# A change to a kernel

A Trainium2 kernel in raw Bass. Each change is traced through the code before it is run; then its result is given, and at the end why.

## The inputs

From the reference program:

~~~python
kernel_name = 'mk_dlrm_tower_d1_rec_r8_f8fbd5'
~~~

The reference program's inputs, by name, type and shape:

~~~text
r_dense_x: float32 [512, 128]
ids: int32 [512, 26]
tbl_0: float32 [1000, 128]
tbl_1: float32 [1250, 128]
tbl_2: float32 [12500, 128]
tbl_3: float32 [125000, 128]
tbl_4: float32 [1250, 128]
tbl_5: float32 [1000, 128]
tbl_6: float32 [1250, 128]
tbl_7: float32 [1250, 128]
tbl_8: float32 [1000, 128]
tbl_9: float32 [12500, 128]
tbl_10: float32 [1250, 128]
tbl_11: float32 [12500, 128]
tbl_12: float32 [1000, 128]
tbl_13: float32 [12500, 128]
tbl_14: float32 [12500, 128]
tbl_15: float32 [1000, 128]
tbl_16: float32 [12500, 128]
tbl_17: float32 [12500, 128]
tbl_18: float32 [12500, 128]
tbl_19: float32 [1000, 128]
tbl_20: float32 [1250, 128]
tbl_21: float32 [1000, 128]
tbl_22: float32 [1250, 128]
tbl_23: float32 [1250, 128]
tbl_24: float32 [1000, 128]
tbl_25: float32 [1250, 128]
W_top1: float32 [479, 512]
b_top1: float32 [512]
W_top2: float32 [512, 256]
b_top2: float32 [256]
W_top3: float32 [256, 1]
~~~

## The kernel

This version passes the check below.

~~~python
from contextlib import ExitStack
import concourse.bass as bass
from concourse import mybir
F32 = mybir.dt.float32
BF16 = mybir.dt.bfloat16
F16 = mybir.dt.float16
I32 = mybir.dt.int32
ALU = mybir.AluOpType
ACT = mybir.ActivationFunctionType
P = 128
B, D = 512, 128
FIELDS = 26
VECS = FIELDS + 1
QUAD = 32
TILES = B // P
PICKED = [0, 5, 8, 12]
SMALL = 1000
ROWS_EACH = 8
SP_ROWS = SMALL // ROWS_EACH
PARTS = 3
GATHERED = [f for f in range(FIELDS) if f not in PICKED]
K = len(PICKED)
ORDER = PICKED + [FIELDS] + GATHERED
EARLY = 16
E_BLOCKS = [list(range(k, min(k + 4, EARLY))) for k in range(K, EARLY, 4)]
L_BLOCKS = [list(range(k, min(k + 4, VECS))) for k in range(EARLY, VECS, 4)]
BLOCKS = E_BLOCKS + L_BLOCKS
NE, NB = len(E_BLOCKS), len(BLOCKS)
FIELD_CUT = ORDER[EARLY]
GROUP = P // QUAD
GROUPS = P // GROUP
HOLDS = QUAD // EARLY
E_STEPS = EARLY // (GROUP * HOLDS)
L_STEPS = (VECS - EARLY + GROUP - 1) // GROUP
STEPS = E_STEPS + L_STEPS
FILL = 16
HALVES = GROUPS // FILL
FILLS = 2 * HALVES
N1, N2 = 512, 256
C1, C2 = N1 // P, N2 // P
def build(nc, x, ids, picked_ids, picked_tables, tables, w1_pairs, w1_dense, b1, w2, b2, w3, out):
    x_v = x.rearrange("(p t) d -> p t d", t=TILES)
    ids_v = ids.rearrange("(p t) f -> p t f", t=TILES)
    with ExitStack() as ctx:
        def sb(name, shape, dt=F32):
            return ctx.enter_context(nc.sbuf_tensor(name, shape, dt))
        def pb(name, shape):
            return ctx.enter_context(nc.psum_tensor(name, shape, F32))
        def sem(name):
            return ctx.enter_context(nc.semaphore(name))
        row_no = sb("row_no", [P, ROWS_EACH])
        ids_all = sb("ids_all", [P, 2, B], I32)
        ids_f = sb("ids_f", [P, 2, B], F16)
        hot = sb("hot", [P, 2, ROWS_EACH, B], BF16)
        tbl = sb("tbl", [P, 2, ROWS_EACH, D])
        rest = sb("rest", [P, 2, ROWS_EACH, D])
        part = sb("part", [P, 2, PARTS, ROWS_EACH, D], BF16)
        found = sb("found", [D, K, B])
        ident = sb("ident", [P, P])
        idx = sb("idx", [P, FIELDS], I32)
        rows = sb("rows", [P, VECS - K, D])
        xt = sb("xt", [D, P, QUAD])
        zt = sb("zt", [P, STEPS, P])
        w1p_sb = sb("w1p_sb", [P, STEPS, N1])
        w1d_sb = sb("w1d_sb", [P, N1])
        w2_sb = sb("w2_sb", [P, C1, N2])
        w3_sb = sb("w3_sb", [P, C2])
        b1_sb = sb("b1_sb", [P, C1])
        b2_sb = sb("b2_sb", [P, C2])
        h1 = sb("h1", [P, C1, P])
        h2 = sb("h2", [P, C2, P])
        y_sb = sb("y_sb", [P, TILES])
        tp = pb("tp", [P, 2, 4, P])
        gram = pb("gram", [P, 2, FILL, 64])
        ps1 = pb("ps1", [P, C1, P])
        ps2 = pb("ps2", [P, 4, P])
        s_sp = sem("sp_cleared")
        s_pool = sem("pool_cleared")
        s_zero = sem("ident_zeroed")
        s_ident = sem("ident_ready")
        s_no = sem("row_no_ready")
        s_pad = sem("pads_zeroed")
        s_ids = [sem(f"picked_ids_in_{i}") for i in range(2)]
        s_tbl = [sem(f"picked_table_in_{i}") for i in range(2)]
        s_idf = sem("ids_converted")
        s_hi = sem("part_0_ready")
        s_rest = sem("rest_ready")
        s_mid = sem("part_1_ready")
        s_lo = sem("part_2_ready")
        s_hot = sem("one_hot_ready")
        s_look = sem("looked_up")
        s_found = sem("found_copied")
        s_idx = [sem("idx_low_in"), sem("idx_high_in")]
        s_dense = sem("dense_in")
        s_rows = [sem(f"rows_in_{k}") for k in range(NB)]
        s_w1 = sem("w1_in")
        s_w2 = sem("w2_in")
        s_tr = [sem(f"transposed_{k}") for k in range(NB)]
        s_xt = sem("xt_blocks_ready")
        s_xp = sem("xt_picked_ready")
        s_gram = sem("gram_ready")
        s_za = sem("z_copied_act")
        s_zv = sem("z_copied_dve")
        s_l1 = sem("layer1_ready")
        s_h1 = sem("h1_ready")
        s_l2 = sem("layer2_ready")
        s_ua = sem("upper_z_copied_act")
        s_uv = sem("upper_z_copied_dve")
        s_h2 = sem("h2_ready")
        s_l3 = sem("layer3_ready")
        s_y = sem("y_ready")
        s_out = sem("out_written")
        block = ctx.enter_context(nc.Block())
        gathers = [16 * sum(ORDER[p] < FIELDS for p in blk) for blk in BLOCKS]
        def z_copies(eng, copy, t, f, samples, upper, done):
            b0 = GROUP * FILL * (f % HALVES)
            early = f < HALVES
            cols = EARLY if early else GROUP * L_STEPS
            steps = slice(0, E_STEPS) if early else slice(E_STEPS, STEPS)
            for half in (1, 0) if early else (0,):
                height = EARLY if early and half == 0 else QUAD
                if early and half == 0:
                    eng.wait_ge(upper, HALVES * t + (f + 1))
                for s in samples:
                    for q in range(GROUP):
                        first = s * cols + GROUP * half + q
                        last = copy(
                            zt[QUAD * q:QUAD * q + height, steps,
                               b0 + s:b0 + GROUP * FILL:GROUP].rearrange("p j g -> p g j"),
                            gram[QUAD * s:QUAD * s + height, f % 2, :,
                                 first:(s + 1) * cols:GROUP * HOLDS if early else GROUP])
                if half == 1:
                    last.then_inc(upper, 1)
            last.then_inc(done, 1)
        @block.sync
        def _(sp):
            def early_loads(t):
                sp.dma_start(idx[:, 0:FIELD_CUT], ids_v[:, bass.ds(t, 1), 0:FIELD_CUT]).then_inc(s_idx[0], 16)
                sp.dma_start(rows[:, 0, :], x_v[:, bass.ds(t, 1), :]).then_inc(s_dense, 16)
            def late_loads(t):
                sp.dma_start(idx[:, FIELD_CUT:], ids_v[:, bass.ds(t, 1), FIELD_CUT:]).then_inc(s_idx[1], 16)
            early_loads(0)
            late_loads(0)
            for k in range(K):
                if k >= 2:
                    sp.wait_ge(s_hot, k - 1)
                sp.dma_start(ids_all[:, k % 2, :],
                             picked_ids[k:k + 1, :].to_broadcast([P, B])).then_inc(s_ids[k % 2], 16)
                if k >= 2:
                    sp.wait_ge(s_rest, k - 1)
                sp.dma_start(tbl[0:SP_ROWS, k % 2],
                             picked_tables[k].rearrange("(p c) d -> p c d", c=ROWS_EACH)).then_inc(s_tbl[k % 2], 16)
            sp.dma_start(w1p_sb[:, :, :], w1_pairs).then_inc(s_w1, 16)
            sp.dma_start(w1d_sb[:, :], w1_dense).then_inc(s_w1, 16)
            sp.dma_start(w2_sb[:, :, :], w2.rearrange("(c p) n -> p c n", p=P)).then_inc(s_w2, 16)
            sp.dma_start(w3_sb[:, :], w3).then_inc(s_w2, 16)
            sp.dma_start(b1_sb[:, :], b1).then_inc(s_w2, 16)
            sp.dma_start(b2_sb[:, :], b2).then_inc(s_w2, 16)
            with sp.Fori(1, TILES) as t:
                for k in range(NE):
                    sp.wait_ge(s_tr[k], t + 1)
                sp.sem_inc(s_sp, 1)
                early_loads(t)
                for k in range(NE, NB):
                    sp.wait_ge(s_tr[k], t + 1)
                sp.sem_inc(s_sp, 1)
                late_loads(t)
            sp.wait_ge(s_y, TILES + 1)
            sp.dma_start(out.rearrange("(p t) o -> p (t o)", t=TILES), y_sb[:, :]).then_inc(s_out, 16)
            sp.wait_ge(s_out, 16)
        @block.gpsimd
        def _(pool):
            pool.iota(row_no[:, :], [[1, ROWS_EACH]], base=0, channel_multiplier=ROWS_EACH,
                      allow_small_or_imprecise_dtypes=True).then_inc(s_no, 1)
            pool.memset(ident[:, :], 0.0).then_inc(s_zero, 1)
            pool.wait_ge(s_zero, 1)
            pool.affine_select(out=ident[:, :], in_=ident[:, :], compare_op=ALU.not_equal, fill=1.0,
                               base=0, pattern=[[-1, P]], channel_multiplier=1).then_inc(s_ident, 1)
            with pool.Fori(0, TILES) as t:
                for k, blk in enumerate(BLOCKS):
                    if k in (0, NE):
                        pool.wait_ge(s_idx[k // NE], 16 * t + 16)
                        for m in (range(NE) if k == 0 else range(NE, NB)):
                            pool.wait_ge(s_tr[m], t + 1)
                        pool.sem_inc(s_pool, 1)
                    for p in blk:
                        f = ORDER[p]
                        if f < FIELDS:
                            pool.indirect_dma_start(
                                rows[:, p - K, :], None, tables[f][:, :],
                                bass.IndirectOffsetOnAxis(ap=idx[:, f:f + 1], axis=0),
                            ).then_inc(s_rows[k], 16)
        @block.scalar
        def _(act):
            def copy(dst, src):
                return act.activation(dst, src, ACT.Copy)
            act.sem_inc(s_za, 1)
            act.sem_inc(s_h1, 1)
            act.sem_inc(s_y, 1)
            for k in range(K):
                i = k % 2
                act.wait_ge(s_ids[i], 16 * (k // 2 + 1))
                copy(ids_f[:, i, :], ids_all[:, i, :]).then_inc(s_idf, 1)
                act.wait_ge(s_tbl[i], 16 * (k // 2 + 1))
                if k >= 2:
                    act.wait_ge(s_look, k - 1)
                copy(part[0:SP_ROWS, i, 0], tbl[0:SP_ROWS, i]).then_inc(s_hi, 1)
                act.wait_ge(s_rest, k + 1)
                copy(part[0:SP_ROWS, i, 1], rest[0:SP_ROWS, i]).then_inc(s_mid, 1)
                if k >= 1:
                    act.wait_ge(s_look, k)
                    copy(found[:, k - 1, :], gram[:, (k - 1) % 2, 0:8, :].rearrange("d a b -> d (a b)")).then_inc(s_found, 1)
            act.wait_ge(s_look, K)
            copy(found[:, K - 1, :], gram[:, (K - 1) % 2, 0:8, :].rearrange("d a b -> d (a b)")).then_inc(s_found, 1)
            act.wait_ge(s_found, K)
            act.wait_ge(s_w2, 64)
            with act.Fori(0, TILES) as t:
                act.wait_ge(s_gram, FILLS * t + 1)
                for half in range(HOLDS):
                    last = copy(xt[:, :, half * EARLY:half * EARLY + K].rearrange("d b k -> d k b"),
                                found[:, :, bass.ds(t * P, P)])
                last.then_inc(s_xp, 1)
                act.wait_ge(s_l1, t + 1)
                for f in range(FILLS):
                    act.wait_ge(s_gram, FILLS * t + (f + 2))
                    z_copies(act, copy, t, f, (0, 1), s_ua, s_za)
                act.wait_ge(s_l1, t + 2)
                for c in range(C1):
                    act.activation(h1[:, c, :], ps1[:, c, :], ACT.Relu, bias=b1_sb[:, c:c + 1]).then_inc(s_h1, 1)
                act.wait_ge(s_l2, t + 1)
                for c in range(C2):
                    act.activation(h2[:, c, :], ps2[:, c, :], ACT.Relu, bias=b2_sb[:, c:c + 1]).then_inc(s_h2, 1)
                act.wait_ge(s_l3, t + 1)
                copy(y_sb[:, bass.ds(t, 1)], ps2[:, C2, 0:1]).then_inc(s_y, 1)
        @block.vector
        def _(dve):
            dve.sem_inc(s_xt, 1)
            dve.sem_inc(s_zv, 1)
            dve.memset(xt[:, :, VECS:VECS + 1], 0.0).then_inc(s_pad, 1)
            dve.wait_ge(s_no, 1)
            for k in range(K):
                i = k % 2
                dve.wait_ge(s_idf, k + 1)
                if k >= 2:
                    dve.wait_ge(s_look, k - 1)
                for c in range(ROWS_EACH):
                    last = dve.tensor_scalar(hot[0:SP_ROWS, i, c, :], ids_f[0:SP_ROWS, i, :],
                                             row_no[0:SP_ROWS, c:c + 1], None, ALU.is_equal)
                last.then_inc(s_hot, 1)
                dve.wait_ge(s_hi, k + 1)
                dve.tensor_tensor(rest[0:SP_ROWS, i], tbl[0:SP_ROWS, i], part[0:SP_ROWS, i, 0],
                                  ALU.subtract).then_inc(s_rest, 1)
                dve.wait_ge(s_mid, k + 1)
                dve.tensor_tensor(part[0:SP_ROWS, i, 2], rest[0:SP_ROWS, i], part[0:SP_ROWS, i, 1],
                                  ALU.subtract).then_inc(s_lo, 1)
            with dve.Fori(0, TILES) as t:
                def xt_block(k):
                    dve.wait_ge(s_tr[k], t + 2)
                    blk = BLOCKS[k]
                    src = tp[:, k % 2, 0:len(blk), :].rearrange("d f b -> d b f")
                    if k < NE:
                        dst = xt[:, :, :].rearrange("d b (r v) -> d b r v", r=HOLDS)[:, :, :, blk[0]:blk[-1] + 1]
                        src = src.unsqueeze(2).broadcast_to([D, P, HOLDS, len(blk)])
                    else:
                        dst = xt[:, :, blk[0]:blk[-1] + 1]
                    dve.tensor_copy(dst, src).then_inc(s_xt, 1)
                def z_fill(f):
                    dve.wait_ge(s_gram, FILLS * t + (f + 2))
                    z_copies(dve, dve.tensor_copy, t, f, (2, 3), s_uv, s_zv)
                dve.wait_ge(s_gram, FILLS * t + 1)
                for k in range(NE):
                    xt_block(k)
                dve.wait_ge(s_l1, t + 1)
                for f in range(HALVES):
                    z_fill(f)
                for k in range(NE, NB):
                    xt_block(k)
                for f in range(HALVES, FILLS):
                    z_fill(f)
        @block.tensor
        def _(pe):
            for k in range(NB):
                pe.sem_inc(s_tr[k], 1)
            pe.sem_inc(s_gram, 1)
            pe.sem_inc(s_l1, 1)
            for k in range(K):
                i = k % 2
                pe.wait_ge(s_hot, k + 1)
                if k >= 2:
                    pe.wait_ge(s_found, k - 1)
                for n, ready in enumerate((s_hi, s_mid, s_lo)):
                    pe.wait_ge(ready, k + 1)
                    for c in range(ROWS_EACH):
                        last = pe.matmul(gram[:, i, 0:8, :].rearrange("d a b -> d (a b)"),
                                         part[0:SP_ROWS, i, n, c, :], hot[0:SP_ROWS, i, c, :],
                                         start=n == 0 and c == 0, stop=n == PARTS - 1 and c == ROWS_EACH - 1)
                last.then_inc(s_look, 1)
            pe.wait_ge(s_ident, 1)
            pe.wait_ge(s_found, K)
            pe.wait_ge(s_pad, 1)
            pe.wait_ge(s_w1, 32)
            pe.wait_ge(s_w2, 64)
            with pe.Fori(0, TILES) as t:
                def transposes(k):
                    if k == 0:
                        pe.wait_ge(s_dense, 16 * t + 16)
                    pe.wait_ge(s_rows[k], gathers[k] * t + gathers[k])
                    pe.wait_ge(s_xt, NB * t + (1 if k < 2 else k))
                    for i, p in enumerate(BLOCKS[k]):
                        last = pe.transpose(tp[:, k % 2, i, :], rows[:, p - K, :], ident[:, :])
                    last.then_inc(s_tr[k], 1)
                def products(f):
                    prev = FILLS * t + (1 if f < 2 else f)
                    pe.wait_ge(s_za, prev)
                    pe.wait_ge(s_zv, prev)
                    v0, v1 = (0, EARLY) if f < HALVES else (EARLY, EARLY + GROUP * L_STEPS)
                    for g in range(FILL):
                        b0 = ((f % HALVES) * FILL + g) * GROUP
                        last = pe.matmul(
                            gram[:, f % 2, g, 0:GROUP * (v1 - v0)].rearrange("p (s v) -> p s v", s=GROUP),
                            xt[:, b0:b0 + GROUP, :].rearrange("d s v -> d (s v)"),
                            xt[:, b0:b0 + GROUP, v0:v1], start=True, stop=True)
                    last.then_inc(s_gram, 1)
                def layer1(steps, first):
                    for c in range(C1):
                        if first:
                            pe.matmul(ps1[:, c, :], w1d_sb[:, c * P:(c + 1) * P], xt[:, :, K],
                                      start=c == 0, stop=False, skip_group_check=True)
                        for j in steps:
                            last = pe.matmul(ps1[:, c, :], w1p_sb[:, j, c * P:(c + 1) * P], zt[:, j, :],
                                             start=False, stop=j == STEPS - 1, skip_group_check=True)
                    return last
                for k in range(NE):
                    transposes(k)
                pe.wait_ge(s_xt, NB * t + (NE + 1))
                pe.wait_ge(s_xp, t + 1)
                for f in range(HALVES):
                    products(f)
                for k in range(NE, NB):
                    transposes(k)
                pe.wait_ge(s_h1, C1 * t + 1)
                pe.wait_ge(s_za, FILLS * t + (HALVES + 1))
                pe.wait_ge(s_zv, FILLS * t + (HALVES + 1))
                layer1(range(E_STEPS), True)
                pe.wait_ge(s_xt, NB * t + (NB + 1))
                for f in range(HALVES, FILLS):
                    products(f)
                pe.wait_ge(s_za, FILLS * t + (FILLS + 1))
                pe.wait_ge(s_zv, FILLS * t + (FILLS + 1))
                layer1(range(E_STEPS, STEPS), False).then_inc(s_l1, 1)
                pe.wait_ge(s_h1, C1 * t + (C1 + 1))
                pe.wait_ge(s_y, t + 1)
                for c in range(C2):
                    for j in range(C1):
                        last = pe.matmul(ps2[:, c, :], w2_sb[:, j, c * P:(c + 1) * P], h1[:, j, :],
                                         start=j == 0, stop=j == C1 - 1)
                last.then_inc(s_l2, 1)
                pe.wait_ge(s_h2, C2 * t + C2)
                for c in range(C2):
                    last = pe.matmul(ps2[:, C2, 0:1], h2[:, c, :], w3_sb[:, c:c + 1], start=c == 0, stop=c == C2 - 1)
                last.then_inc(s_l3, 1)
def pair_rows():
    row = {}
    for i in range(VECS):
        for j in range(i + 1, VECS):
            row[i, j] = len(row)
    nothing = VECS * (VECS - 1) // 2 + D
    out = [[nothing] * STEPS for _ in range(P)]
    for q in range(GROUP):
        for r in range(QUAD):
            for j in range(STEPS):
                if j < E_STEPS:
                    a, b = r % EARLY, GROUP * (HOLDS * j + r // EARLY) + q
                else:
                    a, b = r, EARLY + GROUP * (j - E_STEPS) + q
                if a < b < VECS:
                    out[QUAD * q + r][j] = row[min(ORDER[a], ORDER[b]), max(ORDER[a], ORDER[b])]
    return out
def kernel(**inputs):
    import numpy as np
    import concourse.bacc as bacc
    from concourse.bass_utils import run_bass_kernel_spmd as run
    nc = bacc.Bacc("TRN2", target_bir_lowering=False, num_devices=1)
    arrays = {}
    def give(name, a):
        arrays[name] = np.ascontiguousarray(a)
        return nc.dram_tensor(name, a.shape, mybir.dt.from_np(arrays[name].dtype), kind="ExternalInput").ap()
    w1 = np.asarray(inputs["W_top1"])
    padded = np.concatenate([w1, np.zeros((1, N1), w1.dtype)])
    ids = np.asarray(inputs["ids"])
    args = [
        give("x", inputs["r_dense_x"]), give("ids", ids),
        give("picked_ids", ids.reshape(P, TILES, FIELDS)[:, :, PICKED].transpose(2, 1, 0).reshape(K, B)),
        give("picked_tables", np.stack([np.asarray(inputs[f"tbl_{f}"]) for f in PICKED])),
        {f: give(f"tbl_{f}", inputs[f"tbl_{f}"]) for f in GATHERED},
        give("w1_pairs", padded[np.array(pair_rows())]),
        give("w1_dense", w1[-D:]),
        give("b1", np.asarray(inputs["b_top1"]).reshape(C1, P).T),
        give("w2", inputs["W_top2"]),
        give("b2", np.asarray(inputs["b_top2"]).reshape(C2, P).T),
        give("w3", np.asarray(inputs["W_top3"]).reshape(C2, P).T),
    ]
    out = nc.dram_tensor("y", (B, 1), F32, kind="ExternalOutput").ap()
    build(nc, *args, out)
    return run(nc, [arrays], core_ids=[0]).results[0]["y"]
~~~

## The check

Each version is built for the chip and then run in the instruction-level simulator with its race detector on. The run must end, and the outputs must be finite and agree with the reference within bounds. A version can fail by a data race, a semaphore race, a deadlock, NaN or inf, wrong values, a read of memory that it has not written, or a refusal by the build. The simulator fills memory that was never written with NaN and refuses most reads of bytes that still belong to an earlier tile. The race detector takes semaphore waits and drains, with what follows from them, as order. Queue order serves between TensorE's matmuls and transposes, except in the row-tile case below; on another engine it does not order a compute instruction's write after an earlier compute instruction's read, whatever the distance. It also counts as data races, when nothing orders them, two engines on one PSUM bank and 32-partition quadrant, reads included; two matmuls from different row tiles of one tiling mode into one bank and quadrant; and two Pool instructions in which different Q7 cores both read or both write the same 16 partitions, the cores being counted from each operand's start partition. A wait on an engine's compute instruction covers its earlier compute instructions. Most reads of SBUF or PSUM bytes last written under another tensor's name are refused, padding included.

## Change 1, to the kernel above

~~~diff
--- before.py
+++ after.py
@@ -21,25 +21,22 @@
 GATHERED = [f for f in range(FIELDS) if f not in PICKED]
 K = len(PICKED)
 ORDER = PICKED + [FIELDS] + GATHERED
-EARLY = 16
-E_BLOCKS = [list(range(k, min(k + 4, EARLY))) for k in range(K, EARLY, 4)]
-L_BLOCKS = [list(range(k, min(k + 4, VECS))) for k in range(EARLY, VECS, 4)]
-BLOCKS = E_BLOCKS + L_BLOCKS
-NE, NB = len(E_BLOCKS), len(BLOCKS)
-FIELD_CUT = ORDER[EARLY]
+AHEAD = K + 1
+BLOCKS = [list(range(k, min(k + 4, VECS))) for k in range(AHEAD, VECS, 4)]
+NB = len(BLOCKS)
+LOW = NB // 2
+FIELD_CUT = ORDER[BLOCKS[LOW][0]]
 GROUP = P // QUAD
 GROUPS = P // GROUP
-HOLDS = QUAD // EARLY
-E_STEPS = EARLY // (GROUP * HOLDS)
-L_STEPS = (VECS - EARLY + GROUP - 1) // GROUP
-STEPS = E_STEPS + L_STEPS
-FILL = 16
-HALVES = GROUPS // FILL
-FILLS = 2 * HALVES
+STEPS = (VECS + GROUP - 1) // GROUP
+COLS = STEPS * GROUP
+SPARE = QUAD - VECS
+XROWS = GROUP * SPARE * STEPS
+FILL = 8
+FILLS = GROUPS // FILL
 N1, N2 = 512, 256
 C1, C2 = N1 // P, N2 // P
-def build(nc, x, ids, picked_ids, picked_tables, tables, w1_pairs, w1_dense, b1, w2, b2, w3, out):
-    x_v = x.rearrange("(p t) d -> p t d", t=TILES)
+def build(nc, x_t, ids, picked_ids, picked_tables, tables, w1, b1, w2, b2, w3, out):
     ids_v = ids.rearrange("(p t) f -> p t f", t=TILES)
     with ExitStack() as ctx:
         def sb(name, shape, dt=F32):
@@ -55,14 +52,13 @@
         tbl = sb("tbl", [P, 2, ROWS_EACH, D])
         rest = sb("rest", [P, 2, ROWS_EACH, D])
         part = sb("part", [P, 2, PARTS, ROWS_EACH, D], BF16)
-        found = sb("found", [D, K, B])
+        found = sb("found", [D, AHEAD, B])
         ident = sb("ident", [P, P])
         idx = sb("idx", [P, FIELDS], I32)
-        rows = sb("rows", [P, VECS - K, D])
+        rows = sb("rows", [P, VECS - AHEAD, D])
         xt = sb("xt", [D, P, QUAD])
         zt = sb("zt", [P, STEPS, P])
-        w1p_sb = sb("w1p_sb", [P, STEPS, N1])
-        w1d_sb = sb("w1d_sb", [P, N1])
+        w1_sb = sb("w1_sb", [P, STEPS, N1])
         w2_sb = sb("w2_sb", [P, C1, N2])
         w3_sb = sb("w3_sb", [P, C2])
         b1_sb = sb("b1_sb", [P, C1])
@@ -71,7 +67,7 @@
         h2 = sb("h2", [P, C2, P])
         y_sb = sb("y_sb", [P, TILES])
         tp = pb("tp", [P, 2, 4, P])
-        gram = pb("gram", [P, 2, FILL, 64])
+        gram = pb("gram", [P, 2, FILL, P])
         ps1 = pb("ps1", [P, C1, P])
         ps2 = pb("ps2", [P, 4, P])
         s_sp = sem("sp_cleared")
@@ -92,6 +88,7 @@
         s_found = sem("found_copied")
         s_idx = [sem("idx_low_in"), sem("idx_high_in")]
         s_dense = sem("dense_in")
+        s_spare = sem("spare_rows_in")
         s_rows = [sem(f"rows_in_{k}") for k in range(NB)]
         s_w1 = sem("w1_in")
         s_w2 = sem("w2_in")
@@ -104,43 +101,34 @@
         s_l1 = sem("layer1_ready")
         s_h1 = sem("h1_ready")
         s_l2 = sem("layer2_ready")
-        s_ua = sem("upper_z_copied_act")
-        s_uv = sem("upper_z_copied_dve")
         s_h2 = sem("h2_ready")
         s_l3 = sem("layer3_ready")
         s_y = sem("y_ready")
         s_out = sem("out_written")
         block = ctx.enter_context(nc.Block())
-        gathers = [16 * sum(ORDER[p] < FIELDS for p in blk) for blk in BLOCKS]
-        def z_copies(eng, copy, t, f, samples, upper, done):
-            b0 = GROUP * FILL * (f % HALVES)
-            early = f < HALVES
-            cols = EARLY if early else GROUP * L_STEPS
-            steps = slice(0, E_STEPS) if early else slice(E_STEPS, STEPS)
-            for half in (1, 0) if early else (0,):
-                height = EARLY if early and half == 0 else QUAD
-                if early and half == 0:
-                    eng.wait_ge(upper, HALVES * t + (f + 1))
-                for s in samples:
-                    for q in range(GROUP):
-                        first = s * cols + GROUP * half + q
-                        last = copy(
-                            zt[QUAD * q:QUAD * q + height, steps,
-                               b0 + s:b0 + GROUP * FILL:GROUP].rearrange("p j g -> p g j"),
-                            gram[QUAD * s:QUAD * s + height, f % 2, :,
-                                 first:(s + 1) * cols:GROUP * HOLDS if early else GROUP])
-                if half == 1:
-                    last.then_inc(upper, 1)
+        gathers = [16 * len(blk) for blk in BLOCKS]
+        def z_copies(copy, f, samples, done):
+            b0 = GROUP * FILL * f
+            for s in samples:
+                for q in range(GROUP):
+                    last = copy(
+                        zt[QUAD * q:QUAD * q + VECS, :, b0 + s:b0 + GROUP * FILL:GROUP].rearrange("p j g -> p g j"),
+                        gram[QUAD * s:QUAD * s + VECS, f % 2, :, s * COLS + q:(s + 1) * COLS:GROUP])
             last.then_inc(done, 1)
         @block.sync
         def _(sp):
-            def early_loads(t):
+            def low_ids(t):
                 sp.dma_start(idx[:, 0:FIELD_CUT], ids_v[:, bass.ds(t, 1), 0:FIELD_CUT]).then_inc(s_idx[0], 16)
-                sp.dma_start(rows[:, 0, :], x_v[:, bass.ds(t, 1), :]).then_inc(s_dense, 16)
-            def late_loads(t):
+            def high_ids(t):
                 sp.dma_start(idx[:, FIELD_CUT:], ids_v[:, bass.ds(t, 1), FIELD_CUT:]).then_inc(s_idx[1], 16)
-            early_loads(0)
-            late_loads(0)
+            def spare_rows(t):
+                for q in range(GROUP):
+                    n = SPARE * STEPS
+                    sp.dma_start(zt[QUAD * q + VECS:QUAD * (q + 1), :, :],
+                                 x_t[n * q:n * (q + 1), bass.ds(t, 1), :].rearrange("(i j) t b -> i (j t) b", j=STEPS)
+                                 ).then_inc(s_spare, 16)
+            low_ids(0)
+            high_ids(0)
             for k in range(K):
                 if k >= 2:
                     sp.wait_ge(s_hot, k - 1)
@@ -150,22 +138,26 @@
                     sp.wait_ge(s_rest, k - 1)
                 sp.dma_start(tbl[0:SP_ROWS, k % 2],
                              picked_tables[k].rearrange("(p c) d -> p c d", c=ROWS_EACH)).then_inc(s_tbl[k % 2], 16)
-            sp.dma_start(w1p_sb[:, :, :], w1_pairs).then_inc(s_w1, 16)
-            sp.dma_start(w1d_sb[:, :], w1_dense).then_inc(s_w1, 16)
+            sp.dma_start(found[:, K, :], x_t[0:D].rearrange("d t b -> d (t b)")).then_inc(s_dense, 16)
+            sp.dma_start(w1_sb[:, :, :], w1).then_inc(s_w1, 16)
+            spare_rows(0)
             sp.dma_start(w2_sb[:, :, :], w2.rearrange("(c p) n -> p c n", p=P)).then_inc(s_w2, 16)
             sp.dma_start(w3_sb[:, :], w3).then_inc(s_w2, 16)
             sp.dma_start(b1_sb[:, :], b1).then_inc(s_w2, 16)
             sp.dma_start(b2_sb[:, :], b2).then_inc(s_w2, 16)
             with sp.Fori(1, TILES) as t:
-                for k in range(NE):
+                for k in range(LOW):
                     sp.wait_ge(s_tr[k], t + 1)
                 sp.sem_inc(s_sp, 1)
-                early_loads(t)
-                for k in range(NE, NB):
+                low_ids(t)
+                for k in range(LOW, NB):
                     sp.wait_ge(s_tr[k], t + 1)
                 sp.sem_inc(s_sp, 1)
-                late_loads(t)
-            sp.wait_ge(s_y, TILES + 1)
+                high_ids(t)
+                sp.wait_ge(s_l1, t)
+                sp.sem_inc(s_sp, 1)
+                spare_rows(t)
+            sp.wait_ge(s_y, TILES)
             sp.dma_start(out.rearrange("(p t) o -> p (t o)", t=TILES), y_sb[:, :]).then_inc(s_out, 16)
             sp.wait_ge(s_out, 16)
         @block.gpsimd
@@ -178,25 +170,21 @@
                                base=0, pattern=[[-1, P]], channel_multiplier=1).then_inc(s_ident, 1)
             with pool.Fori(0, TILES) as t:
                 for k, blk in enumerate(BLOCKS):
-                    if k in (0, NE):
-                        pool.wait_ge(s_idx[k // NE], 16 * t + 16)
-                        for m in (range(NE) if k == 0 else range(NE, NB)):
+                    if k in (0, LOW):
+                        pool.wait_ge(s_idx[k // LOW], 16 * t + 16)
+                        for m in (range(LOW) if k == 0 else range(LOW, NB)):
                             pool.wait_ge(s_tr[m], t + 1)
                         pool.sem_inc(s_pool, 1)
                     for p in blk:
                         f = ORDER[p]
-                        if f < FIELDS:
-                            pool.indirect_dma_start(
-                                rows[:, p - K, :], None, tables[f][:, :],
-                                bass.IndirectOffsetOnAxis(ap=idx[:, f:f + 1], axis=0),
-                            ).then_inc(s_rows[k], 16)
+                        pool.indirect_dma_start(
+                            rows[:, p - AHEAD, :], None, tables[f][:, :],
+                            bass.IndirectOffsetOnAxis(ap=idx[:, f:f + 1], axis=0),
+                        ).then_inc(s_rows[k], 16)
         @block.scalar
         def _(act):
             def copy(dst, src):
                 return act.activation(dst, src, ACT.Copy)
-            act.sem_inc(s_za, 1)
-            act.sem_inc(s_h1, 1)
-            act.sem_inc(s_y, 1)
             for k in range(K):
                 i = k % 2
                 act.wait_ge(s_ids[i], 16 * (k // 2 + 1))
@@ -209,34 +197,44 @@
                 copy(part[0:SP_ROWS, i, 1], rest[0:SP_ROWS, i]).then_inc(s_mid, 1)
                 if k >= 1:
                     act.wait_ge(s_look, k)
-                    copy(found[:, k - 1, :], gram[:, (k - 1) % 2, 0:8, :].rearrange("d a b -> d (a b)")).then_inc(s_found, 1)
+                    copy(found[:, k - 1, :], gram[:, (k - 1) % 2, 0:4, :].rearrange("d a b -> d (a b)")).then_inc(s_found, 1)
             act.wait_ge(s_look, K)
-            copy(found[:, K - 1, :], gram[:, (K - 1) % 2, 0:8, :].rearrange("d a b -> d (a b)")).then_inc(s_found, 1)
+            copy(found[:, K - 1, :], gram[:, (K - 1) % 2, 0:4, :].rearrange("d a b -> d (a b)")).then_inc(s_found, 1)
             act.wait_ge(s_found, K)
+            act.wait_ge(s_dense, 16)
             act.wait_ge(s_w2, 64)
-            with act.Fori(0, TILES) as t:
-                act.wait_ge(s_gram, FILLS * t + 1)
-                for half in range(HOLDS):
-                    last = copy(xt[:, :, half * EARLY:half * EARLY + K].rearrange("d b k -> d k b"),
-                                found[:, :, bass.ds(t * P, P)])
-                last.then_inc(s_xp, 1)
+            def hidden2(t):
+                act.wait_ge(s_l2, t)
+                for c in range(C2):
+                    act.activation(h2[:, c, :], ps2[:, c, :], ACT.Relu, bias=b2_sb[:, c:c + 1]).then_inc(s_h2, 1)
+            def result(t):
+                act.wait_ge(s_l3, t)
+                copy(y_sb[:, bass.ds(t - 1, 1)], ps2[:, C2, 0:1]).then_inc(s_y, 1)
+            def tile(t, follows):
+                if follows:
+                    act.wait_ge(s_gram, FILLS * t)
+                copy(xt[:, :, 0:AHEAD].rearrange("d b k -> d k b"),
+                     found[:, :, bass.ds(t * P, P)]).then_inc(s_xp, 1)
+                if follows:
+                    act.wait_ge(s_l1, t)
+                for f in range(FILLS):
+                    act.wait_ge(s_gram, FILLS * t + (f + 1))
+                    z_copies(copy, f, (0, 1), s_za)
+                if follows:
+                    hidden2(t)
                 act.wait_ge(s_l1, t + 1)
-                for f in range(FILLS):
-                    act.wait_ge(s_gram, FILLS * t + (f + 2))
-                    z_copies(act, copy, t, f, (0, 1), s_ua, s_za)
-                act.wait_ge(s_l1, t + 2)
                 for c in range(C1):
                     act.activation(h1[:, c, :], ps1[:, c, :], ACT.Relu, bias=b1_sb[:, c:c + 1]).then_inc(s_h1, 1)
-                act.wait_ge(s_l2, t + 1)
-                for c in range(C2):
-                    act.activation(h2[:, c, :], ps2[:, c, :], ACT.Relu, bias=b2_sb[:, c:c + 1]).then_inc(s_h2, 1)
-                act.wait_ge(s_l3, t + 1)
-                copy(y_sb[:, bass.ds(t, 1)], ps2[:, C2, 0:1]).then_inc(s_y, 1)
+                if follows:
+                    result(t)
+            tile(0, False)
+            with act.Fori(1, TILES) as t:
+                tile(t, True)
+            hidden2(TILES)
+            result(TILES)
         @block.vector
         def _(dve):
-            dve.sem_inc(s_xt, 1)
-            dve.sem_inc(s_zv, 1)
-            dve.memset(xt[:, :, VECS:VECS + 1], 0.0).then_inc(s_pad, 1)
+            dve.memset(xt[:, :, VECS:QUAD], 0.0).then_inc(s_pad, 1)
             dve.wait_ge(s_no, 1)
             for k in range(K):
                 i = k % 2
@@ -253,36 +251,25 @@
                 dve.wait_ge(s_mid, k + 1)
                 dve.tensor_tensor(part[0:SP_ROWS, i, 2], rest[0:SP_ROWS, i], part[0:SP_ROWS, i, 1],
                                   ALU.subtract).then_inc(s_lo, 1)
-            with dve.Fori(0, TILES) as t:
-                def xt_block(k):
+            def tile(t, follows):
+                if follows:
+                    dve.wait_ge(s_gram, FILLS * t)
+                for k, blk in enumerate(BLOCKS):
                     dve.wait_ge(s_tr[k], t + 2)
-                    blk = BLOCKS[k]
-                    src = tp[:, k % 2, 0:len(blk), :].rearrange("d f b -> d b f")
-                    if k < NE:
-                        dst = xt[:, :, :].rearrange("d b (r v) -> d b r v", r=HOLDS)[:, :, :, blk[0]:blk[-1] + 1]
-                        src = src.unsqueeze(2).broadcast_to([D, P, HOLDS, len(blk)])
-                    else:
-                        dst = xt[:, :, blk[0]:blk[-1] + 1]
-                    dve.tensor_copy(dst, src).then_inc(s_xt, 1)
-                def z_fill(f):
-                    dve.wait_ge(s_gram, FILLS * t + (f + 2))
-                    z_copies(dve, dve.tensor_copy, t, f, (2, 3), s_uv, s_zv)
-                dve.wait_ge(s_gram, FILLS * t + 1)
-                for k in range(NE):
-                    xt_block(k)
-                dve.wait_ge(s_l1, t + 1)
-                for f in range(HALVES):
-                    z_fill(f)
-                for k in range(NE, NB):
-                    xt_block(k)
-                for f in range(HALVES, FILLS):
-                    z_fill(f)
+                    dve.tensor_copy(xt[:, :, blk[0]:blk[-1] + 1],
+                                    tp[:, k % 2, 0:len(blk), :].rearrange("d f b -> d b f")).then_inc(s_xt, 1)
+                if follows:
+                    dve.wait_ge(s_l1, t)
+                for f in range(FILLS):
+                    dve.wait_ge(s_gram, FILLS * t + (f + 1))
+                    z_copies(dve.tensor_copy, f, (2, 3), s_zv)
+            tile(0, False)
+            with dve.Fori(1, TILES) as t:
+                tile(t, True)
         @block.tensor
         def _(pe):
             for k in range(NB):
                 pe.sem_inc(s_tr[k], 1)
-            pe.sem_inc(s_gram, 1)
-            pe.sem_inc(s_l1, 1)
             for k in range(K):
                 i = k % 2
                 pe.wait_ge(s_hot, k + 1)
@@ -291,90 +278,95 @@
                 for n, ready in enumerate((s_hi, s_mid, s_lo)):
                     pe.wait_ge(ready, k + 1)
                     for c in range(ROWS_EACH):
-                        last = pe.matmul(gram[:, i, 0:8, :].rearrange("d a b -> d (a b)"),
+                        last = pe.matmul(gram[:, i, 0:4, :].rearrange("d a b -> d (a b)"),
                                          part[0:SP_ROWS, i, n, c, :], hot[0:SP_ROWS, i, c, :],
                                          start=n == 0 and c == 0, stop=n == PARTS - 1 and c == ROWS_EACH - 1)
                 last.then_inc(s_look, 1)
             pe.wait_ge(s_ident, 1)
             pe.wait_ge(s_found, K)
             pe.wait_ge(s_pad, 1)
-            pe.wait_ge(s_w1, 32)
+            pe.wait_ge(s_w1, 16)
             pe.wait_ge(s_w2, 64)
-            with pe.Fori(0, TILES) as t:
-                def transposes(k):
-                    if k == 0:
-                        pe.wait_ge(s_dense, 16 * t + 16)
-                    pe.wait_ge(s_rows[k], gathers[k] * t + gathers[k])
-                    pe.wait_ge(s_xt, NB * t + (1 if k < 2 else k))
-                    for i, p in enumerate(BLOCKS[k]):
-                        last = pe.transpose(tp[:, k % 2, i, :], rows[:, p - K, :], ident[:, :])
-                    last.then_inc(s_tr[k], 1)
-                def products(f):
-                    prev = FILLS * t + (1 if f < 2 else f)
-                    pe.wait_ge(s_za, prev)
-                    pe.wait_ge(s_zv, prev)
-                    v0, v1 = (0, EARLY) if f < HALVES else (EARLY, EARLY + GROUP * L_STEPS)
-                    for g in range(FILL):
-                        b0 = ((f % HALVES) * FILL + g) * GROUP
-                        last = pe.matmul(
-                            gram[:, f % 2, g, 0:GROUP * (v1 - v0)].rearrange("p (s v) -> p s v", s=GROUP),
-                            xt[:, b0:b0 + GROUP, :].rearrange("d s v -> d (s v)"),
-                            xt[:, b0:b0 + GROUP, v0:v1], start=True, stop=True)
-                    last.then_inc(s_gram, 1)
-                def layer1(steps, first):
-                    for c in range(C1):
-                        if first:
-                            pe.matmul(ps1[:, c, :], w1d_sb[:, c * P:(c + 1) * P], xt[:, :, K],
-                                      start=c == 0, stop=False, skip_group_check=True)
-                        for j in steps:
-                            last = pe.matmul(ps1[:, c, :], w1p_sb[:, j, c * P:(c + 1) * P], zt[:, j, :],
-                                             start=False, stop=j == STEPS - 1, skip_group_check=True)
-                    return last
-                for k in range(NE):
-                    transposes(k)
-                pe.wait_ge(s_xt, NB * t + (NE + 1))
-                pe.wait_ge(s_xp, t + 1)
-                for f in range(HALVES):
-                    products(f)
-                for k in range(NE, NB):
-                    transposes(k)
-                pe.wait_ge(s_h1, C1 * t + 1)
-                pe.wait_ge(s_za, FILLS * t + (HALVES + 1))
-                pe.wait_ge(s_zv, FILLS * t + (HALVES + 1))
-                layer1(range(E_STEPS), True)
-                pe.wait_ge(s_xt, NB * t + (NB + 1))
-                for f in range(HALVES, FILLS):
-                    products(f)
-                pe.wait_ge(s_za, FILLS * t + (FILLS + 1))
-                pe.wait_ge(s_zv, FILLS * t + (FILLS + 1))
-                layer1(range(E_STEPS, STEPS), False).then_inc(s_l1, 1)
-                pe.wait_ge(s_h1, C1 * t + (C1 + 1))
-                pe.wait_ge(s_y, t + 1)
+            def transposes(t, k, follows):
+                pe.wait_ge(s_rows[k], gathers[k] * t + gathers[k])
+                if k >= 2:
+                    pe.wait_ge(s_xt, NB * t + (k - 1))
+                elif follows:
+                    pe.wait_ge(s_xt, NB * t)
+                for i, p in enumerate(BLOCKS[k]):
+                    last = pe.transpose(tp[:, k % 2, i, :], rows[:, p - AHEAD, :], ident[:, :])
+                last.then_inc(s_tr[k], 1)
+            def products(t, f, follows):
+                if f >= 2 or follows:
+                    for done in (s_za, s_zv):
+                        pe.wait_ge(done, FILLS * t + (f - 1) if f >= 2 else FILLS * t)
+                for g in range(FILL):
+                    b0 = (f * FILL + g) * GROUP
+                    last = pe.matmul(
+                        gram[:, f % 2, g, 0:GROUP * COLS].rearrange("p (s v) -> p s v", s=GROUP),
+                        xt[:, b0:b0 + GROUP, :].rearrange("d s v -> d (s v)"),
+                        xt[:, b0:b0 + GROUP, 0:COLS], start=True, stop=True)
+                last.then_inc(s_gram, 1)
+            def layer1(t, follows):
+                pe.wait_ge(s_spare, 16 * GROUP * t + 16 * GROUP)
+                for done in (s_za, s_zv):
+                    pe.wait_ge(done, FILLS * t + FILLS)
+                if follows:
+                    pe.wait_ge(s_h1, C1 * t)
+                for c in range(C1):
+                    for j in range(STEPS):
+                        last = pe.matmul(ps1[:, c, :], w1_sb[:, j, c * P:(c + 1) * P], zt[:, j, :],
+                                         start=j == 0, stop=j == STEPS - 1)
+                last.then_inc(s_l1, 1)
+            def layer2(t, follows):
+                pe.wait_ge(s_h1, C1 * t)
+                if follows:
+                    pe.wait_ge(s_y, t - 1)
                 for c in range(C2):
                     for j in range(C1):
                         last = pe.matmul(ps2[:, c, :], w2_sb[:, j, c * P:(c + 1) * P], h1[:, j, :],
                                          start=j == 0, stop=j == C1 - 1)
                 last.then_inc(s_l2, 1)
-                pe.wait_ge(s_h2, C2 * t + C2)
+            def layer3(t):
+                pe.wait_ge(s_h2, C2 * t)
                 for c in range(C2):
-                    last = pe.matmul(ps2[:, C2, 0:1], h2[:, c, :], w3_sb[:, c:c + 1], start=c == 0, stop=c == C2 - 1)
+                    last = pe.matmul(ps2[:, C2, 0:1], h2[:, c, :], w3_sb[:, c:c + 1],
+                                     start=c == 0, stop=c == C2 - 1)
                 last.then_inc(s_l3, 1)
+            def tile(t, follows, layers):
+                for k in range(NB):
+                    transposes(t, k, follows)
+                pe.wait_ge(s_xt, NB * t + NB)
+                pe.wait_ge(s_xp, t + 1)
+                for f in range(FILLS):
+                    products(t, f, follows)
+                if follows:
+                    layer2(t, layers)
+                layer1(t, follows)
+                if follows:
+                    layer3(t)
+            tile(0, False, False)
+            tile(1, True, False)
+            with pe.Fori(2, TILES) as t:
+                tile(t, True, True)
+            layer2(TILES, True)
+            layer3(TILES)
 def pair_rows():
     row = {}
     for i in range(VECS):
         for j in range(i + 1, VECS):
             row[i, j] = len(row)
-    nothing = VECS * (VECS - 1) // 2 + D
+    pairs = len(row)
+    nothing = pairs + D
     out = [[nothing] * STEPS for _ in range(P)]
     for q in range(GROUP):
         for r in range(QUAD):
             for j in range(STEPS):
-                if j < E_STEPS:
-                    a, b = r % EARLY, GROUP * (HOLDS * j + r // EARLY) + q
-                else:
-                    a, b = r, EARLY + GROUP * (j - E_STEPS) + q
-                if a < b < VECS:
-                    out[QUAD * q + r][j] = row[min(ORDER[a], ORDER[b]), max(ORDER[a], ORDER[b])]
+                b = GROUP * j + q
+                if r >= VECS:
+                    out[QUAD * q + r][j] = pairs + min((q * SPARE + r - VECS) * STEPS + j, D)
+                elif r < b < VECS:
+                    out[QUAD * q + r][j] = row[min(ORDER[r], ORDER[b]), max(ORDER[r], ORDER[b])]
     return out
 def kernel(**inputs):
     import numpy as np
@@ -387,14 +379,14 @@
         return nc.dram_tensor(name, a.shape, mybir.dt.from_np(arrays[name].dtype), kind="ExternalInput").ap()
     w1 = np.asarray(inputs["W_top1"])
     padded = np.concatenate([w1, np.zeros((1, N1), w1.dtype)])
-    ids = np.asarray(inputs["ids"])
+    ids, x = np.asarray(inputs["ids"]), np.asarray(inputs["r_dense_x"])
     args = [
-        give("x", inputs["r_dense_x"]), give("ids", ids),
+        give("x_t", np.concatenate([x, np.zeros((B, XROWS - D), x.dtype)], 1).reshape(P, TILES, XROWS).transpose(2, 1, 0)),
+        give("ids", ids),
         give("picked_ids", ids.reshape(P, TILES, FIELDS)[:, :, PICKED].transpose(2, 1, 0).reshape(K, B)),
         give("picked_tables", np.stack([np.asarray(inputs[f"tbl_{f}"]) for f in PICKED])),
         {f: give(f"tbl_{f}", inputs[f"tbl_{f}"]) for f in GATHERED},
-        give("w1_pairs", padded[np.array(pair_rows())]),
-        give("w1_dense", w1[-D:]),
+        give("w1", padded[np.array(pair_rows())]),
         give("b1", np.asarray(inputs["b_top1"]).reshape(C1, P).T),
         give("w2", inputs["W_top2"]),
         give("b2", np.asarray(inputs["b_top2"]).reshape(C2, P).T),
~~~

### Trace

1. The hunks, in order.
- Constants: `AHEAD`=5. `BLOCKS` start at 5, 9, 13, 17, 21 and 25, so `NB`=6, `LOW`=3, `STEPS`=7, `COLS`=28, `SPARE`=5, `XROWS`=140, `FILL`=8 and `FILLS`=4.
- Buffers: `found` gets a fifth slot, `rows` falls to 22 slots, `w1_sb` replaces two tensors, and `gram` becomes [P,2,8,128].
- Semaphores: `s_spare` is added, `s_ua` and `s_uv` go, and the initial increments of `s_za`, `s_h1`, `s_y`, `s_xt`, `s_zv`, `s_gram` and `s_l1` go.
- `z_copies`: 27 rows, all seven steps, no halves.
- SP: one dense load into `found`; `spare_rows(t)` loads x into `zt` partitions 27-31 of each quadrant.
- Pool: all blocks gather, split at `LOW`.
- ACT, DVE and PE: the first tiles are peeled, and layers 2 and 3 run one tile late.
- `pair_rows` and the host arrays: the dense weights move into spare rows.

2. Space. `gram` is 2·8·128·4 = 8192 bytes per partition, four banks as before. `tp` takes two banks, `ps1` one and `ps2` one, which makes eight. SBUF grows by 2048 for `found`, 4096 for pair weights and 1024 for `zt`, less 2048 for `w1d_sb` and 512 for `rows`. The large entries (`hot` 16384, `xt` 16384, `w1_sb` 14336, `part` 12288, `rows` 11264, `found` 10240) leave the total near 115 KiB, far below the limit.

3. Does a matmul cross a bank? Output `gram[:, f % 2, g, 0:112]` starts at g·512 bytes, so four fit a bank and none crosses. The lookup writes `gram[:, i, 0:4, :]`, exactly 512 fp32, one bank. Each product is a closed group (`start=True, stop=True`), so cleared bits harm nothing. The moving operand is 4×28 columns, and column 27 is inside the memset `xt[:, :, VECS:QUAD]`, awaited through `s_pad`. The stationary operand reads columns 0-31: ACT writes 0-4, DVE 5-26 and the memset 27-31. All are covered.

4. Mapping. Fill f, product g has b0 = 32f+4g. The copy for sample s writes columns 32f+s, step 4, eight of them. The source `s*COLS + q:(s+1)*COLS:GROUP` has seven elements for each q from 0 to 3, so both sides are [27,8,7]. `zt[32q+r, j]` holds v_r·v_(4j+q), and `pair_rows` uses b = 4j+q with r<b<27. Both sides use the same `ORDER`. Start partitions are 0/32/64/96 for compute, while start 27 occurs only in a DMA.

5. Spare rows. SP reads `x_t[35q:35(q+1), t]` as i=5, j=7, so x index = (5q+i)·7+j. The weight index is `pairs + min((q * SPARE + r - VECS) * STEPS + j, D)`, the same with i=r-27. For q=3, i=4, j=6 it is 139: x is zero there and the weight row is 351+128=479, the appended zero row of 480. Does `"(i j) t b -> i (j t) b"` merge legally? The j stride is 512 and t has count 1, so one pattern with stride 512 describes it. Whether the builder merges around a count of one is not visible, and nothing printed shows a refusal. The result [5,7,128] matches the destination.

6. The dense vector. `found[:, K, :]` takes `x_t[0:D]` as (t b), and `picked_ids` is transposed (2,1,0) into the same t·128+p order. ACT waits `s_dense` 16 and `s_found` K before reading `found[:, :, bass.ds(t * P, P)]`. The old wait on `s_dense` at PE guarded `rows[:, 0]`, which no longer holds x.

7. Gathers. `ORDER[17]` is 16, so `FIELD_CUT`=16. Blocks 0-2 use fields 1-15 and blocks 3-5 use 16-25. Pool takes `s_idx[0]` at k=0 and `s_idx[1]` at k=3. Five blocks add 64 and the last 32, matching `gathers`. At t=1 Pool waits `s_tr[m]` ≥ 2, so tile 0's transposes are done and their `s_rows` waits met; no later increment can fill an earlier wait. SP reloads `idx` after the same transposes, which imply finished gathers.

8. `tp` and `xt`. Transposes of block k≥2 wait `s_xt` ≥ 6t+k-1, the count after block k-2. Blocks 0 and 1 wait 6t in later tiles. DVE waits `s_tr[k]` ≥ t+2: with the retained initial 1, tile 0 gives 2. Both ACT and DVE wait `s_gram` ≥ 4t before rewriting `xt`, which is the end of tile t-1's products. PE waits 6t+6 and `s_xp` t+1 before products.

9. `gram` reuse. Fill f≥2 waits `s_za` and `s_zv` ≥ 4t+f-1; after fill f-2 they stand at 4t+f-1. Fills 0 and 1 of t≥1 wait 4t. For t=0 the last readers are the found copies, covered by `s_found` ≥ 4. ACT reads quadrants 0 and 1, DVE quadrants 2 and 3, so a shared bank is not a shared quadrant; the Trainium skill's PSUM page states the collision per bank × quadrant. PE writes the other pair of banks meanwhile.

10. `zt` reuse. ACT, DVE and SP all wait `s_l1` ≥ t before writing tile t; that is layer 1 of tile t-1 complete. They write disjoint bytes: even with the `s_ua` and `s_uv` waits gone, copies reach rows 0-26 only, and samples differ by column. Layer 1 waits `s_spare` 64(t+1), all four DMAs, and `s_za`, `s_zv` 4t+4. Could the next tile's spare DMAs supply a missing count? They are issued only after `s_l1` ≥ t+1, beyond that wait. The DMA page asks for the full count, and this is one.

11. Delayed layers, t=1. PE runs `layer2(1)` with `s_h1` ≥ 4, which ACT reached in tile 0. Then `layer1(1)` waits 4 for `ps1`, and `layer3(1)` waits `s_h2` ≥ 2. ACT does its z copies, `hidden2(1)` on `s_l2` ≥ 1, then `s_l1` ≥ 2, `h1`, and `result(1)` on `s_l3` ≥ 1. No circle: layer 2 needs only ACT's previous tile, and layer 1 needs z copies that precede `hidden2`. At t=2, `layer2` adds `s_y` ≥ 1, from ACT's tile 1. The tail waits `s_h1` 16, `s_y` 3 and `s_h2` 8. `s_y` ends at 4, SP's wait.

12. WAR in the delayed layers. `h1` is rewritten after `s_l1` ≥ t+1, and `layer2(t)` is earlier on PE, so the wait covers it. `h2` is rewritten after `s_l2` ≥ t, later than `layer3(t-1)`. `ps2` is rewritten by `layer2` after `s_y` ≥ t-1, which also covers the earlier `hidden2` reads, and by `layer3` after `s_h2` ≥ 2t. `ps1` is rewritten after `s_h1` ≥ 4t. While ACT reads `ps2`, PE can be in `layer1` on `ps1`, another bank. While ACT reads `ps1`, PE can be in `layer3` on `ps2`.

13. SP order. In trip t it issues low ids, high ids, then waits `s_l1` ≥ t. That needs tile t-1's spare rows and gathers, issued earlier, and work of PE, ACT and DVE that waits on no later SP load. No circle arises for t=1, 2 or 3. Removed initial increments match the lowered thresholds one for one: old `FILLS*t+f+2` for `s_gram` is now f+1, and `s_l1` t+1 is now t.

14. Weighing. No fault was found. The riskiest new access is the SP write into `zt` partitions 27-31, closed by `sp.wait_ge(s_l1, t)` and PE's `s_spare` wait. The remaining doubt is the merge `(j t)` and some unseen build rule. The forecast is that the version passes.

Verdict before the run: it passes the check (chance of passing: 88 in 100).

### Result

The version passed the check.

## Why change 1 passed

A near version deadlocked:

~~~text
DeadlockException: Deadlock detected!
simulate(): machine quiescent with 5 timeline(s) still parked — deadlock:
  The program has branches, so an instruction said to be still to come may never run.
  Core 0: SP is stuck at I-126 (DMACopy, kernel.py:161): y_ready (Sem146) is 4 and must be >= 5. Everything found on this core that adds to it has run; ACT I-390 (Activation, kernel.py:187) is the last in program order.
  Core 0: PL is stuck at I-1103 (EventSemaphore): barrier_Pool_Activation_PE_DVE_SP_gather (Sem96) is 3 and must be >= 4. SP I-1100 (Drain, just after kernel.py:161) would add 1, but comes 2 instructions after I-126, where SP is stuck.
[cut]
~~~

From that version to this one:

~~~diff
--- before.py
+++ after.py
@@ -158,5 +158,5 @@
                 sp.sem_inc(s_sp, 1)
                 spare_rows(t)
-            sp.wait_ge(s_y, TILES + 1)
+            sp.wait_ge(s_y, TILES)
             sp.dma_start(out.rearrange("(p t) o -> p (t o)", t=TILES), y_sb[:, :]).then_inc(s_out, 16)
             sp.wait_ge(s_out, 16)
~~~

A wait must not exceed the total that its semaphore can reach. This rule follows from the code. The change removes `act.sem_inc(s_y, 1)`, so `s_y` starts at 0. Only `result(t)` adds to it, once for each `t` from 1 to 4 (tiles 0 to 3): three calls in the `Fori(1, TILES)` trips and one after the loop. It ends at 4, and `sp.wait_ge(s_y, TILES)` asks for exactly 4.

The near version kept `TILES + 1`. Its message shows this: `y_ready` is 4 and must be >= 5, and everything that adds to it has run. SP I-126, the output DMA, never issues, and Pool I-1103 stays in the closing barrier, short of the increment from SP I-1100. In the kernel before the change, the extra initial increment made `TILES + 1` right.

Other thresholds drop with their increments too, among them `s_gram` to `FILLS * t + (f + 1)`, `s_l1` to `t`, `s_xt` to `NB * t`, and `layer2` to `s_y` >= `t - 1`. `s_tr` keeps its increment of 1 and its `t + 2`.

The delayed layers close no circle. `layer2(t)` needs only work of ACT's preceding `tile` call (`h1` and, where it waits on `s_y`, `result(t - 1)`), `layer1(t)` needs z copies that ACT makes before `hidden2(t)`, and `layer3(t)` comes after both. The new `zt` DMA waits on `s_l1` >= `t`, and `layer1` waits for all 64 of that tile's `s_spare`.

On a chip. No chip run of this version is shown, and a pass in the simulator leaves that open.

The trace in hindsight. The forecast was right. Steps 11 and 13 decided it: `s_y` ends at 4, "SP's wait", and the removed increments match the lowered thresholds. Step 2 is false in one figure: "near 115 KiB". The SBUF tensors add up to 114,872 bytes, about 112 KiB; the conclusion stands. The other counts hold when recomputed. The doubt in step 5, whether `(i j) t b -> i (j t) b` merges around a count of one, rested on unseen builder behaviour; the passing result settles it for this builder. The doubt about a further build rule is settled as well.

To carry over. When a change removes a semaphore's initial increment, recount its final total and compare it with every wait on it, including the single wait after the loops on another engine.
